# A change to a kernel

A Trainium2 kernel in raw Bass. Each change is traced through the code before it is run; then its result is given, and at the end why.

## The inputs

From the reference program:

~~~python
kernel_name = 'mk_seq_preln_d1_jaxref_r4_a3904e'
_drawn_inputs = setup_inputs
def setup_inputs(seed: int=0):
    np.random.seed(seed)
    _w = jnp.asarray
    def _L0_attn_setup():
        import jax, jax.numpy as jnp
        from jax import lax
        import numpy as np
        B, S, D = (4, 512, 256)
        D_INNER, D_STATE, D_CONV = (512, 16, 4)
        def silu(v):
            return v * jax.nn.sigmoid(v)
        key = jax.random.key(seed)
        ks = jax.random.split(key, 7)
        return {'x': jax.random.normal(ks[0], (B, S, D), jnp.float32), 'w_in': jax.random.normal(ks[1], (D, 2 * D_INNER), jnp.float32) * 0.02, 'conv_w': jax.random.normal(ks[2], (D_INNER, 1, D_CONV), jnp.float32) * 0.1, 'conv_b': jax.random.normal(ks[3], (D_INNER,), jnp.float32) * 0.01, 'w_B': jax.random.normal(ks[4], (D_INNER, D_STATE), jnp.float32) * 0.02, 'w_C': jax.random.normal(ks[5], (D_STATE, D_INNER), jnp.float32) * 0.02, 'w_out': jax.random.normal(ks[6], (D_INNER, D), jnp.float32) * 0.02}
    _L0_attn_in = _L0_attn_setup()
    def _L0_ffn_setup():
        import jax, jax.numpy as jnp
        import numpy as np
        TOP_K = 2
        key = jax.random.key(seed)
        ks = jax.random.split(key, 6)
        B, S, D, E = (8, 1024, 256, 8)
        s = 1.0 / np.sqrt(D)
        return {'x': jax.random.normal(ks[0], (B, S, D), dtype=jnp.float32), 'Wr': jax.random.normal(ks[1], (D, E), dtype=jnp.float32) * s, 'br': jnp.zeros((E,), dtype=jnp.float32), 'W1': jax.random.normal(ks[2], (E, D, D), dtype=jnp.float32) * s, 'b1': jnp.zeros((E, D), dtype=jnp.float32), 'W2': jax.random.normal(ks[3], (E, D, D), dtype=jnp.float32) * s, 'b2': jnp.zeros((E, D), dtype=jnp.float32)}
    _L0_ffn_in = _L0_ffn_setup()
    _d = {'L0_attn_x': _L0_attn_in['x'], 'L0_attn_w_in': _L0_attn_in['w_in'], 'L0_attn_conv_w': _L0_attn_in['conv_w'], 'L0_attn_conv_b': _L0_attn_in['conv_b'], 'L0_attn_w_B': _L0_attn_in['w_B'], 'L0_attn_w_C': _L0_attn_in['w_C'], 'L0_attn_w_out': _L0_attn_in['w_out'], 'L0_ffn_Wr': _L0_ffn_in['Wr'], 'L0_ffn_br': _L0_ffn_in['br'], 'L0_ffn_W1': _L0_ffn_in['W1'], 'L0_ffn_b1': _L0_ffn_in['b1'], 'L0_ffn_W2': _L0_ffn_in['W2'], 'L0_ffn_b2': _L0_ffn_in['b2']}
    _x0 = _d['L0_attn_x']
    _d['L0_attn_x'] = jax.random.normal(jax.random.fold_in(jax.random.key(seed), 1), (8, 1024, 256), dtype=_x0.dtype)
    del _x0
    return _d
def setup_inputs(seed=0):
    import zlib
    import numpy as np
    out = dict(_drawn_inputs(seed))
    spreads = {'L0_ffn_br': (0.0, 0.1), 'L0_ffn_b1': (0.0, 0.8), 'L0_ffn_b2': (0.0, 2.0)}
    factors = {'L0_attn_w_in': 8.0,
     'L0_attn_conv_w': 8.0,
     'L0_attn_conv_b': 8.0,
     'L0_attn_w_B': 8.0,
     'L0_attn_w_C': 8.0,
     'L0_attn_w_out': 8.0,
     'L0_ffn_Wr': 3.65,
     'L0_ffn_W1': 3.131,
     'L0_ffn_W2': 2.772}
    for name, (base, spread) in spreads.items():
        noise = np.random.default_rng([zlib.crc32(name.encode()), seed]).standard_normal(out[name].shape)
        drawn = base * np.exp(spread * noise) if base else spread * noise
        out[name] = jnp.asarray(drawn.astype(out[name].dtype))
    for name, factor in factors.items():
        out[name] = (out[name] * factor).astype(out[name].dtype)
    return out
~~~

## The kernel

This version passes the check below. Parts that the changes do not touch are left out, as marked.

~~~python
from contextlib import ExitStack
import concourse.bass as bass
from concourse import mybir
ALU = mybir.AluOpType
ACT = mybir.ActivationFunctionType
F32 = mybir.dt.float32
F32R = mybir.dt.float32r
U32 = mybir.dt.uint32
P = 128
DECAY, GAIN = 0.9, 0.1
EPS = 1e-5
TOP_K = 2
def build_block(nc, x, w_in, conv_w, conv_b, w_B, w_C, w_out, Wr, br, W1, b1, W2, b2, out):
    B, S, D = x.shape
    DI = w_out.shape[0]
    NST = w_B.shape[1]
    TAPS = conv_w.shape[2]
    E = Wr.shape[1]
    CH = 512
    PER = S // CH
    NC = B * PER
    TT = CH // P
    KD = D // P
    JD = DI // P
    JF = TOP_K * KD
    HALO = TAPS - 1
    REP = P // (2 * NST)
# ... lines 28 to 30 left out
    with ExitStack() as ctx:
        def sb(name, shape, dt=F32):
            return ctx.enter_context(nc.sbuf_tensor(name, shape, dt))
        def sem(name):
            return ctx.enter_context(nc.semaphore(name))
# ... lines 36 to 39 left out
        b_mix = sb("b_mix", [P, JD, P], F32R)
# ... lines 41 to 68 left out
        xn2_hi, xn2_lo = sb("xn2_hi", [P, KD, CH], F32R), sb("xn2_lo", [P, KD, CH], F32R)
        first_tok = sb("first_tok", [P, KD])
        conv = sb("conv", [P, JD, CH + HALO])
        xc_hi, xc_lo = sb("xc_hi", [P, JD, CH], F32R), sb("xc_lo", [P, JD, CH], F32R)
# ... lines 73 to 76 left out
        hid = sb("hid", [P, JF, CH])
        hid_hi, hid_lo = sb("hid_hi", [P, JF, CH], F32R), sb("hid_lo", [P, JF, CH], F32R)
        turn = [ctx.enter_context(nc.psum_tensor(f"turn{k}", [P, CH], F32)) for k in range(KD)]
        tok = [ctx.enter_context(nc.psum_tensor(f"tok{h}", [P, CH], F32)) for h in range(2)]
        blk = [ctx.enter_context(nc.psum_tensor(f"blk{j}", [P, CH], F32)) for j in range(JD)]
# ... lines 82 to 97 left out
        t1_hi, t1_lo = sem("t1_hi"), sem("t1_lo")
        t2_hi, t2_lo = sem("t2_hi"), sem("t2_lo")
# ... lines 100 to 103 left out
        silu_set = sem("silu_set")
        xc_hi_set, xc_lo_set = sem("xc_hi_set"), sem("xc_lo_set")
        z_ready = sem("z_ready")
        gate_set = sem("gate_set")
# ... lines 108 to 112 left out
        mixed = sem("mixed")
        mid_set = sem("mid_set")
        b2_added = sem("b2_added")
        first_set = sem("first_set")
        scored = sem("scored")
        route_step = sem("route_step")
        e_hi, e_lo = sem("e_hi"), sem("e_lo")
        b_sel = sem("b_sel")
        up_ready = sem("up_ready")
        gelu_set = sem("gelu_set")
        g_hi = sem("g_hi")
        g_lo0, g_lo1 = sem("g_lo0"), sem("g_lo1")
        down_ready = sem("down_ready")
        done = sem("done")
        stored = [sem("stored0"), sem("stored1")]
        passed = sem("passed")
        NW = 7 + P // NST
        raw_in, raw_out, raw_c = gate[:], hid[:, 0:JD * D // CH, :], conv[:, 0, 0:DI]
        block = ctx.enter_context(nc.Block())
        def steps(eng, prologue, step, epilogue):
            prologue()
            with eng.Fori(0, NC // 2 - 1) as i:
                step(i * 2, 0, i, True)
                step(i * 2 + 1, 1, i, True)
            step(NC - 2, 0, NC // 2 - 1, False)
            epilogue()
        @block.sync
        def _(sp):
            sp.dma_start(x_in[:], x_t[0]).then_inc(x_loaded, 16)
            sp.dma_start(raw_in.rearrange("p j c -> p (j c)").rearrange("p (k c) -> p k c", k=KD),
                         w_in.rearrange("(k p) c -> p k c", p=P)).then_inc(win_loaded, 16)
            sp.dma_start(tap_w[:], conv_w.rearrange("(j p) o t -> p j (o t)", p=P)).then_inc(w_loaded, 16)
            with nc.allow_non_contiguous_dma(reason="small transposed loads, once"):
                sp.dma_start(tap_b[:], conv_b.rearrange("(j p) -> p j", p=P)).then_inc(w_loaded, 16)
                sp.dma_start(b1_all[:], b1.rearrange("e (k p) -> p e k", p=P)).then_inc(w_loaded, 16)
            sp.dma_start(wb_raw[:], w_B.rearrange("(j p) s -> p j s", p=P)).then_inc(w_loaded, 16)
            for r in range(P // NST):
                sp.dma_start(raw_c[r * NST:(r + 1) * NST, :], w_C).then_inc(w_loaded, 16)
            sp.dma_start(raw_out.rearrange("p h c -> p (h c)").rearrange("p (j c) -> p j c", j=JD),
                         w_out.rearrange("(j p) c -> p j c", p=P)).then_inc(win_loaded, 16)
            sp.dma_start(x_mid[:, 0], x_t[0]).then_inc(res_loaded[0], 16)
            sp.wait_ge(norm1_ready, 1)
            sp.dma_start(x_in[:], x_t[1]).then_inc(x_loaded, 16)
            sp.dma_start(w_router[:], Wr.rearrange("(k p) e -> p k e", p=P)).then_inc(w_loaded, 16)
            sp.dma_start(b_router[:], br.rearrange("(o e) -> o e", o=1)).then_inc(w_loaded, 16)
            sp.dma_start(w1_all[:].rearrange("p e (k d) -> p e k d", k=KD),
                         W1.rearrange("e (k p) d -> p e k d", p=P)).then_inc(e_loaded, 16)
            sp.dma_start(w2_all[:].rearrange("p e (k d) -> p e k d", k=KD),
                         W2.rearrange("e (k p) d -> p e k d", p=P)).then_inc(e_loaded, 16)
            sp.dma_start(b2_all[:], b2.rearrange("(o e) d -> o e d", o=1).broadcast_to([P, E, D])).then_inc(w_loaded, 16)
            sp.dma_start(x_mid[:, 1], x_t[1]).then_inc(res_loaded[1], 16)
            def fetch(c):
                sp.wait_ge(norm1_ready, c)
                sp.dma_start(x_in[:], x_t[c]).then_inc(x_loaded, 16)
            def store(f, q):
                sp.wait_ge(done, f * 2 + 4)
                sp.dma_start(out_t[f], x_mid[:, q]).then_inc(stored[q], 16)
            def refill(c, q, seq):
                sp.wait_ge(stored[q], seq * 16)
                sp.dma_start(x_mid[:, q], x_t[c]).then_inc(res_loaded[q], 16)
            def step(f, q, seq, ahead):
                if ahead:
                    fetch(f + 3)
                store(f, q)
                refill(f + 2, q, seq + 1)
            fetch(2)
            with sp.Fori(0, NC // 2 - 2) as i:
                step(i * 2, 0, i, True)
                step(i * 2 + 1, 1, i, True)
            step(NC - 4, 0, NC // 2 - 2, True)
            step(NC - 3, 1, NC // 2 - 2, False)
            store(NC - 2, 0)
            store(NC - 1, 1)
            for q in range(2):
                sp.wait_ge(stored[q], 16 * (NC // 2))
        @block.gpsimd
        def _(pool):
            nc.gpsimd.memset(minus_half[:], -0.5).then_inc(consts_set, 1)
            nc.gpsimd.memset(ident[:], 0.0).then_inc(consts_set, 1)
            nc.gpsimd.memset(decay[:], DECAY).then_inc(consts_set, 1)
            pool.wait_ge(consts_set, 3)
            nc.gpsimd.affine_select(out=ident[:], in_=ident[:], compare_op=ALU.not_equal, fill=1.0, base=0,
                                    pattern=[[-1, P]], channel_multiplier=1).then_inc(consts_set, 1)
            pool.wait_ge(consts_set, 4)
            def pow1(c):
                pool.wait_ge(stats1_ready, c + 1)
                nc.gpsimd.tensor_tensor(rstd1[:], var_eps1[:], minus_half[:], ALU.pow).then_inc(rstd1_set, 1)
            def norm1(c):
                pool.wait_ge(rstd1_set, c + 1)
                pool.sem_inc(passed, 1)
                for n in range(TT):
                    ins = nc.gpsimd.tensor_scalar(normed[:, n, :], x_in[:, n, :], neg_mean[:, n:n + 1],
                                                  rstd1[:, n:n + 1], ALU.add, ALU.mult)
                ins.then_inc(norm1_ready, 1)
            def pow2(f, h):
                pool.wait_ge(stats2_ready, f * 2 + h + 1)
                n = slice(2 * h, 2 * h + 2)
                nc.gpsimd.tensor_tensor(rstd2[:, n], var_eps2[:, n], minus_half[:, n], ALU.pow).then_inc(rstd2_set, 1)
            def split_conv(a, js):
                for j in js:
                    pool.wait_ge(xc_hi_set, a * JD + j + 1)
                    nc.gpsimd.tensor_tensor(xc_lo[:, j, :], conv[:, j, 0:CH], xc_hi[:, j, :].bitcast(F32),
                                            ALU.subtract).then_inc(xc_lo_set, 1)
            def split_hidden(f):
                for j in range(0, JF, 2):
                    pool.wait_ge(g_hi, f * JF + j + 1)
                    nc.gpsimd.tensor_tensor(hid_lo[:, j, :], hid[:, j, :], hid_hi[:, j, :].bitcast(F32),
                                            ALU.subtract).then_inc(g_lo0, 1)
            def split_y(a):
                for j in range(JD):
                    pool.wait_ge(y_hi_set, a * JD + j + 1)
                    nc.gpsimd.tensor_tensor(y_lo[:, j, :], gate[:, j, :], y_hi[:, j, :].bitcast(F32),
                                            ALU.subtract).then_inc(y_lo_set, 1)
            def add_b2(f, q):
                pool.wait_ge(b_sel, (f - q) * 2 + 4)
                pool.wait_ge(norm2_ready, f * 2 + 2)
                for n in range(TT):
                    ins = nc.gpsimd.tensor_tensor(x_mid[:, q, n, :], x_mid[:, q, n, :], b2_sel[:], ALU.add)
                ins.then_inc(b2_added, 1)
            def prologue():
                pow1(0)
                norm1(0)
                pow1(1)
                pool.wait_ge(turned1, KD)
                norm1(1)
                split_conv(0, range(JD))
                split_y(0)
            def step(f, q, seq, more):
                a = f + 1
                pow2(f, 0)
                split_conv(a, (0, 1))
                pow2(f, 1)
                split_conv(a, (2, 3))
                if more:
                    pow1(a + 1)
                    pool.wait_ge(turned2, f * KD + KD)
                    norm1(a + 1)
                add_b2(f, q)
                split_hidden(f)
                split_y(a)
            def epilogue():
                f = NC - 1
                pow2(f, 0)
                pow2(f, 1)
                add_b2(f, 1)
                split_hidden(f)
            steps(pool, prologue, step, epilogue)
        @block.scalar
        def _(act):
            def hi(dst, src, scale=1.0):
                return nc.scalar.activation(dst, src, ACT.Copy, scale=scale)
            act.wait_ge(win_loaded, 32)
            hi(w_in_hi[:].rearrange("p k c -> p (k c)"), raw_in.rearrange("p j c -> p (j c)")).then_inc(w_hi_set, 1)
            hi(w_out_hi[:].rearrange("p k c -> p (k c)"), raw_out.rearrange("p h c -> p (h c)")).then_inc(w_hi_set, 1)
            act.wait_ge(w_loaded, 16 * NW)
            nc.scalar.activation(state[:, 0, :], raw_c, ACT.Copy, scale=GAIN).then_inc(w_hi_set, 1)
            act.wait_ge(w_hi_set, 3)
            hi(c_mix[:], state[:, 0, :]).then_inc(w_hi_set, 1)
            for r in range(REP):
                hi(b_mix[:, :, 2 * r * NST:(2 * r + 1) * NST], wb_raw[:]).then_inc(w_hi_set, 1)
            def turn1_hi(c):
                for k in range(KD):
                    act.wait_ge(turned1, c * KD + k + 1)
                    hi(xn1_hi[:, k, :], turn[k][:]).then_inc(t1_hi, 1)
            def turn2_hi(f):
                for k in range(KD):
                    act.wait_ge(turned2, f * KD + k + 1)
                    hi(xn2_hi[:, k, :], turn[k][:]).then_inc(t2_hi, 1)
            def first_token(seq):
                act.wait_ge(turned_first, seq + 1)
                for k in range(KD):
                    hi(first_tok[:, k:k + 1], turn[k][:, 0:1]).then_inc(first_set, 1)
            def first_taps(a):
                act.wait_ge(edge_set, a + 1)
                for j in range(JD):
                    act.wait_ge(xp_ready, a * JD + j + 1)
                    nc.scalar.activation(conv[:, j, HALO:HALO + CH], blk[j][:], ACT.Identity, bias=tap_b[:, j:j + 1],
                                         scale=tap_w[:, j, 0:1]).then_inc(tap_first, 1)
            def silu(a, j):
                act.wait_ge(tap_added, a * JD * HALO + (j // 2) * 2 * HALO + 2 * (HALO - 1) + j % 2 + 1)
                nc.scalar.activation(conv[:, j, 0:CH], conv[:, j, 0:CH], ACT.Silu).then_inc(silu_set, 1)
            def silu_hi(a, j):
                act.wait_ge(silu_set, a * JD + j + 1)
                hi(xc_hi[:, j, :], conv[:, j, 0:CH]).then_inc(xc_hi_set, 1)
            def gates(a, j):
                act.wait_ge(z_ready, a * JD + j + 1)
                nc.scalar.activation(gate[:, j, :], blk[j][:], ACT.Silu).then_inc(gate_set, 1)
            def warm(func):
                nc.scalar.activation(unused[:], minus_half[0:1, 0:1], func)
            def choose_w(e, t, which):
                raw, his, scale = ((w1_all, w1_hi, 1.0), (w2_all, w2_hi, 1.0 / TOP_K))[which]
                hi(his[:, t, :], raw[:, bass.ds(e, 1), :].rearrange("p o c -> p (o c)"), scale).then_inc(e_hi, 1)
            def gelus(f):
                for j in range(JF + 1):
                    if j < JF:
                        act.wait_ge(up_ready, f * JF + j + 1)
                        nc.scalar.activation(hid[:, j, :], blk[j][:], ACT.Gelu,
                                             bias=b1_sel[:, j // KD, j % KD:j % KD + 1]).then_inc(gelu_set, 1)
                    if j > 0:
                        act.wait_ge(gelu_set, f * JF + j)
                        hi(hid_hi[:, j - 1, :], hid[:, j - 1, :]).then_inc(g_hi, 1)
            def state_hi(a, qa):
                act.wait_ge(scanned, a + 1)
                hi(state_mix[:], state[:, qa, :]).then_inc(h_hi, 1)
            def y_his(a):
                for j in range(JD):
                    act.wait_ge(y_set, a * JD + j + 1)
                    hi(y_hi[:, j, :], gate[:, j, :]).then_inc(y_hi_set, 1)
# ... lines 321 to 333 left out
            def step(f, q, seq, more):
# ... lines 335 to 352 left out
                if q == 0:
                    act.wait_ge(e_loaded, 32)
                    act.wait_ge(route_step, seq * 3 + 3)
                    act.sem_inc(passed, 1)
                    chosen = []
                    for t in range(TOP_K):
                        chosen.append(nc.scalar.value_load(expert[0:1, t:t + 1], min_val=0, max_val=E - 1))
                        choose_w(chosen[t], t, 0)
                state_hi(a, qa)
                if q == 0:
                    for t in range(TOP_K):
                        choose_w(chosen[t], t, 1)
                    act.wait_ge(b_sel, seq * 4 + 1)
                gelus(f)
                if more:
                    turn1_hi(a + 1)
                y_his(a)
                warm(ACT.Silu)
            def epilogue():
                turn2_hi(NC - 1)
                gelus(NC - 1)
            steps(act, prologue, step, epilogue)
        @block.vector
        def _(dve):
            def lo(dst, src, hi):
                return nc.vector.tensor_tensor(dst, src, hi.bitcast(F32), ALU.subtract)
            dve.sem_inc(done, 2)
            def stats1(c):
                dve.wait_ge(x_loaded, c * 16 + 16)
                for n in range(TT):
                    ins = nc.vector.bn_stats(stats1_t[:, n, :], x_in[:, n, :])
                ins.then_inc(stat1_step, 1)
                if not (isinstance(c, int) and c == 0):
                    dve.wait_ge(norm1_ready, c)
                dve.wait_ge(stat1_step, c * 2 + 1)
                dve.sem_inc(passed, 1)
                for n in range(TT):
                    ins = nc.vector.bn_aggr(mean_var1[:, n, :], stats1_t[:, n, :])
                ins.then_inc(stat1_step, 1)
                dve.wait_ge(stat1_step, c * 2 + 2)
                nc.vector.tensor_scalar(neg_mean[:], mean_var1[:, :, 0], -1.0, None, ALU.mult)
                nc.vector.tensor_scalar(var_eps1[:], mean_var1[:, :, 1], EPS, None, ALU.add).then_inc(stats1_ready, 1)
            def residual(f, q, seq, h):
                if h == 0:
                    dve.wait_ge(res_loaded[q], seq * 16 + 16)
                dve.wait_ge(mixed, f * 2 + h + 1)
                rows = x_mid[:, q, 2 * h:2 * h + 2, :].rearrange("p n d -> p (n d)")
                nc.vector.tensor_tensor(rows, tok[h][:], rows, ALU.add).then_inc(mid_set, 1)
            def stats2(f, q, h, between=(None, None)):
                dve.wait_ge(mid_set, f * 2 + h + 1)
                tiles = (2 * h, 2 * h + 1)
                for n in tiles:
# ... lines 405 to 418 left out
            def norm2(f, q, h):
                dve.wait_ge(rstd2_set, f * 2 + h + 1)
                for n in (2 * h, 2 * h + 1):
                    ins = nc.vector.tensor_scalar(normed[:, n, :], x_mid[:, q, n, :], mean_var2[:, n, 0:1],
                                                  rstd2[:, n:n + 1], ALU.subtract, ALU.mult)
                ins.then_inc(norm2_ready, 1)
            def turn1_lo(c):
                for k in range(KD):
                    dve.wait_ge(t1_hi, c * KD + k + 1)
                    lo(xn1_lo[:, k, :], turn[k][:], xn1_hi[:, k, :]).then_inc(t1_lo, 1)
            def turn2_lo(f):
                for k in range(KD):
                    dve.wait_ge(t2_hi, f * KD + k + 1)
                    lo(xn2_lo[:, k, :], turn[k][:], xn2_hi[:, k, :]).then_inc(t2_lo, 1)
            def tap(a, j, t):
                if t == 1:
                    dve.wait_ge(tap_first, a * JD + j + 1)
                else:
                    dve.wait_ge(tap_added, a * JD * HALO + j // 2 * 2 * HALO + (t - 2) * 2 + j % 2 + 1)
                cols = conv[:, j, HALO - t:HALO - t + CH]
                nc.vector.scalar_tensor_tensor(cols, blk[j][:], tap_w[:, j, t:t + 1], cols, ALU.mult,
                                               ALU.add).then_inc(tap_added, 1)
            def taps(a, pair):
                for t in range(1, TAPS):
                    tap(a, 2 * pair, t)
                    tap(a, 2 * pair + 1, t)
            def hidden_lo(f):
                for j in range(1, JF, 2):
                    dve.wait_ge(g_hi, f * JF + j + 1)
                    lo(hid_lo[:, j, :], hid[:, j, :], hid_hi[:, j, :]).then_inc(g_lo1, 1)
            def edge(c, opens):
                if opens:
                    src = tap_b[:].rearrange("p (j o) -> p j o", o=1).broadcast_to([P, JD, HALO])
                else:
                    src = conv[:, :, CH:CH + HALO]
                if not (isinstance(c, int) and c == 0):
                    dve.wait_ge(xc_lo_set, c * JD)
                nc.vector.tensor_copy(conv[:, :, 0:HALO], src).then_inc(edge_set, 1)
            def scan(a, qa):
                dve.wait_ge(u_ready, a + 1)
                start = 0.0 if qa == 0 else state[:, 0, CH - 1:CH]
                nc.vector.tensor_tensor_scan(state[:, qa, :], decay[:], tok[1][:], start, ALU.mult,
                                             ALU.add).then_inc(scanned, 1)
            def state_lo(a, qa):
                dve.wait_ge(h_hi, a + 1)
                lo(state_mix[P // 2:P, :], state[P // 2:P, qa, :], state_mix[P // 2:P, :]).then_inc(h_lo, 1)
            def ys(a):
                for j in range(JD):
                    dve.wait_ge(c_ready, a * JD + j + 1)
                    nc.vector.tensor_tensor(gate[:, j, :], blk[j][:], gate[:, j, :], ALU.mult).then_inc(y_set, 1)
            def finish(f, q, h):
                dve.wait_ge(down_ready, f * 2 + h + 1)
                dve.wait_ge(b2_added, f + 1)
                rows = x_mid[:, q, 2 * h:2 * h + 2, :].rearrange("p n d -> p (n d)")
                nc.vector.tensor_tensor(rows, tok[h][:], rows, ALU.add).then_inc(done, 1)
            def route(seq):
                dve.wait_ge(scored, seq + 1)
                nc.vector.tensor_tensor(scores[:], tok[0][0:1, 0:E], b_router[:], ALU.add).then_inc(route_step, 1)
                dve.wait_ge(route_step, seq * 3 + 1)
                dve.sem_inc(passed, 1)
                nc.vector.max(best[:], scores[:]).then_inc(route_step, 1)
                dve.wait_ge(route_step, seq * 3 + 2)
                dve.sem_inc(passed, 1)
                nc.vector.max_index(expert[:], best[:], scores[:]).then_inc(route_step, 1)
            def read_choice(seq):
                dve.wait_ge(e_loaded, 32)
                dve.wait_ge(route_step, seq * 3 + 3)
                dve.sem_inc(passed, 1)
                return [nc.vector.value_load(expert[0:1, t:t + 1], min_val=0, max_val=E - 1) for t in range(TOP_K)]
            def choose_w(seq, chosen, which):
                raw, his, los, scale = ((w1_all, w1_hi, w1_lo, 1.0), (w2_all, w2_hi, w2_lo, 1.0 / TOP_K))[which]
                for t, e in enumerate(chosen):
                    dve.wait_ge(e_hi, seq * 4 + which * TOP_K + t + 1)
                    nc.vector.scalar_tensor_tensor(
                        los[:, t, :], raw[:, bass.ds(e, 1), :].rearrange("p o c -> p (o c)"), scale,
                        his[:, t, :].bitcast(F32), ALU.mult, ALU.subtract).then_inc(e_lo, 1)
            def choose_b(seq, chosen):
                for t, e in enumerate(chosen):
                    ins = nc.vector.tensor_copy(b1_sel[:, t, :], b1_all[:, bass.ds(e, 1), :].rearrange("p o k -> p (o k)"))
                ins.then_inc(b_sel, 1)
                nc.vector.tensor_scalar(b2_half[:], b2_all[:, bass.ds(chosen[0], 1), :].rearrange("p o d -> p (o d)"),
                                        1.0 / TOP_K, None, ALU.mult).then_inc(b_sel, 1)
                dve.wait_ge(b_sel, seq * 4 + 2)
                nc.vector.scalar_tensor_tensor(
                    b2_sel[:], b2_all[:, bass.ds(chosen[1], 1), :].rearrange("p o d -> p (o d)"),
                    1.0 / TOP_K, b2_half[:], ALU.mult, ALU.add).then_inc(b_sel, 2)
            def prologue():
                stats1(0)
                dve.wait_ge(w_hi_set, 1)
                lo(w_in_lo[:].rearrange("p k c -> p (k c)"), raw_in.rearrange("p j c -> p (j c)"),
                   w_in_hi[:].rearrange("p k c -> p (k c)")).then_inc(w_lo_set, 1)
                turn1_lo(0)
                dve.wait_ge(w_hi_set, 2)
                lo(w_out_lo[:].rearrange("p k c -> p (k c)"), raw_out.rearrange("p h c -> p (h c)"),
                   w_out_hi[:].rearrange("p k c -> p (k c)")).then_inc(w_lo_set, 1)
                dve.wait_ge(w_hi_set, 4 + REP)
                for r in range(REP):
                    lo(b_mix[:, :, (2 * r + 1) * NST:(2 * r + 2) * NST], wb_raw[:],
                       b_mix[:, :, 2 * r * NST:(2 * r + 1) * NST]).then_inc(w_lo_set, 1)
                for r in (P // 4, 3 * P // 4):
                    rows = slice(r, r + P // 4)
                    lo(c_mix[rows, :], state[rows, 0, :], c_mix[rows, :]).then_inc(w_lo_set, 1)
                edge(0, True)
                stats1(1)
# ... lines 523 to 528 left out
                turn1_lo(1)
                ys(0)
            def step(f, q, seq, more):
                a, qa = f + 1, 1 - q
# ... lines 533 to 536 left out
                tap(a, 2, 2)
                stats2(f, q, 0, (lambda: tap(a, 3, 2), lambda: tap(a, 2, 3)))
                tap(a, 3, 3)
                norm2(f, q, 0)
                residual(f, q, seq, 1)
                stats2(f, q, 1)
                if q == 0:
                    route(seq)
                norm2(f, q, 1)
                if q == 0:
                    chosen = read_choice(seq)
                if more:
                    stats1(a + 1)
                turn2_lo(f)
                if q == 0:
                    choose_w(seq, chosen, 0)
                    choose_b(seq, chosen)
                scan(a, qa)
                state_lo(a, qa)
                if q == 0:
                    choose_w(seq, chosen, 1)
                if more:
                    edge(a + 1, qa == 1)
                hidden_lo(f)
                if more:
                    turn1_lo(a + 1)
                ys(a)
                finish(f, q, 0)
                finish(f, q, 1)
            def epilogue():
                f = NC - 1
                for h in range(2):
                    residual(f, 1, NC // 2 - 1, h)
                    stats2(f, 1, h)
                norm2(f, 1, 0)
                norm2(f, 1, 1)
                turn2_lo(f)
                hidden_lo(f)
                finish(f, 1, 0)
                finish(f, 1, 1)
            steps(dve, prologue, step, epilogue)
        @block.tensor
        def _(pe):
            mm = nc.tensor.matmul
            def turns(tiles, sem_out):
                for k in range(KD):
                    for t in tiles:
                        ins = nc.tensor.transpose(turn[k][:, t * P:(t + 1) * P], normed[:, t, k * P:(k + 1) * P],
                                                  ident[:])
                    if sem_out is not None:
                        ins.then_inc(sem_out, 1)
                return ins
            def turns1(c):
                pe.wait_ge(norm1_ready, c + 1)
                turns(range(TT), turned1)
            def project(j, whi, wlo, his, los, los_ready, c, sem_out):
                dst = blk[j][:]
                for k in range(KD):
                    mm(dst, whi(k), his(k), start=(k == 0), stop=False)
                    mm(dst, wlo(k), his(k), start=False, stop=False)
                for k in range(KD):
                    if los_ready is not None:
                        pe.wait_ge(los_ready, c * KD + k + 1)
                    ins = mm(dst, whi(k), los(k), start=False, stop=(k == KD - 1))
                ins.then_inc(sem_out, 1)
            def in_proj(a, j, part, sem_out):
                cols = slice(part * DI + j * P, part * DI + (j + 1) * P)
                project(j, lambda k: w_in_hi[:, k, cols], lambda k: w_in_lo[:, k, cols],
                        lambda k: xn1_hi[:, k, :], lambda k: xn1_lo[:, k, :],
                        t1_lo if part == 0 and j == 0 else None, a, sem_out)
            def xp(a):
                pe.wait_ge(t1_hi, a * KD + KD)
                for j in range(JD):
                    if not (isinstance(a, int) and a == 0):
                        pe.wait_ge(y_set, a * JD - JD + j + 1)
                    in_proj(a, j, 0, xp_ready)
            def z(a, j):
                pe.wait_ge(tap_added, a * JD * HALO + (j // 2) * 2 * HALO + 2 * (HALO - 1) + j % 2 + 1)
                in_proj(a, j, 1, z_ready)
            def up(f, q, seq, to_turn):
                pe.wait_ge(t2_hi, f * KD + KD)
                for j in range(JF):
                    if q == 0 and j % KD == 0:
                        pe.wait_ge(e_lo, seq * 4 + j // KD + 1)
                    if not (isinstance(f, int) and f == NC - 1):
                        pe.wait_ge(gate_set, f * JD + JD + j + 1)
                    t, m = j // KD, j % KD
                    project(j, lambda k: w1_hi[:, t, k * D + m * P:k * D + (m + 1) * P],
                            lambda k: w1_lo[:, t, k * D + m * P:k * D + (m + 1) * P],
                            lambda k: xn2_hi[:, k, :], lambda k: xn2_lo[:, k, :], t2_lo if j == 0 else None, f, up_ready)
                    if j == 2 and to_turn is not None:
                        turns1(to_turn)
            def tokens(h, j, last, his, los, whi, wlo):
                for n in range(2):
                    rows = slice((2 * h + n) * P, (2 * h + n + 1) * P)
                    dst = tok[h][:, n * D:(n + 1) * D]
                    mm(dst, his[:, j, rows], whi, start=(j == 0 and n == 0), stop=False, skip_group_check=True)
                    mm(dst, his[:, j, rows], wlo, start=False, stop=False, skip_group_check=True)
                    ins = mm(dst, los[:, j, rows], whi, start=False, stop=(last and n == 1), skip_group_check=True)
                return ins
            def down(f, h):
                for j in range(JF):
                    if h == 0:
                        pe.wait_ge((g_lo0, g_lo1)[j % 2], f * (JF // 2) + j // 2 + 1)
                    t, cols = j // KD, slice(j % KD * D, (j % KD + 1) * D)
                    ins = tokens(h, j, j == JF - 1, hid_hi, hid_lo, w2_hi[:, t, cols], w2_lo[:, t, cols])
                ins.then_inc(down_ready, 1)
            def out_proj(f, h):
                pe.wait_ge(done, f * 2 + h + 1)
                for j in range(JD):
                    if h == 0:
                        pe.wait_ge(y_lo_set, f * JD + j + 1)
                    ins = tokens(h, j, j == JD - 1, y_hi, y_lo, w_out_hi[:, j, :], w_out_lo[:, j, :])
                ins.then_inc(mixed, 1)
            def state_in(a):
                for part, ready in ((xc_hi, xc_hi_set), (xc_lo, xc_lo_set)):
                    for j in range(JD):
                        pe.wait_ge(ready, a * JD + j + 1)
                        ins = mm(tok[1][:], b_mix[:, j, :], part[:, j, :], start=(part is xc_hi and j == 0),
                                 stop=(part is xc_lo and j == JD - 1))
                ins.then_inc(u_ready, 1)
            def state_out(a):
                pe.wait_ge(h_lo, a + 1)
                for j in range(JD):
                    if not (isinstance(a, int) and a == 0):
                        pe.wait_ge(gelu_set, (a - 1) * JF + j + 1)
                    mm(blk[j][:], c_mix[:, j * P:(j + 1) * P], state_mix[:], start=True,
                       stop=True).then_inc(c_ready, 1)
            def prologue():
                pe.wait_ge(consts_set, 4)
                turns1(0)
                pe.wait_ge(w_lo_set, 1)
                xp(0)
                for j in range(JD):
                    z(0, j)
                pe.wait_ge(w_lo_set, 4 + REP)
                state_in(0)
                turns1(1)
                pe.wait_ge(gate_set, JD)
                state_out(0)
            def step(f, q, seq, more):
                a = f + 1
                xp(a)
                out_proj(f, 0)
                out_proj(f, 1)
                z(a, 0)
                z(a, 1)
                pe.wait_ge(norm2_ready, f * 2 + 1)
                ins = turns(range(2), None)
                if q == 0:
                    ins.then_inc(turned_first, 1)
                z(a, 2)
                if q == 0:
                    pe.wait_ge(first_set, seq * KD + KD)
                    for k in range(KD):
                        ins = mm(tok[0][0:1, 0:E], first_tok[:, k:k + 1], w_router[:, k, :], start=(k == 0),
                                 stop=(k == KD - 1))
                    ins.then_inc(scored, 1)
                z(a, 3)
                pe.wait_ge(norm2_ready, f * 2 + 2)
                turns(range(2, TT), turned2)
                state_in(a)
                up(f, q, seq, a + 1 if more else None)
                state_out(a)
                if q == 0:
                    pe.wait_ge(e_lo, seq * 4 + 4)
                down(f, 0)
                down(f, 1)
            def epilogue():
                f = NC - 1
                out_proj(f, 0)
                out_proj(f, 1)
                pe.wait_ge(norm2_ready, 2 * NC)
                turns(range(TT), turned2)
                pe.wait_ge(y_set, NC * JD)
                up(f, 1, None, None)
                down(f, 0)
                down(f, 1)
            steps(pe, prologue, step, epilogue)
_INS = ["L0_attn_x", "L0_attn_w_in", "L0_attn_conv_w", "L0_attn_conv_b", "L0_attn_w_B", "L0_attn_w_C",
        "L0_attn_w_out", "L0_ffn_Wr", "L0_ffn_br", "L0_ffn_W1", "L0_ffn_b1", "L0_ffn_W2", "L0_ffn_b2"]
def kernel(**inputs):
    import numpy as _np
    import concourse.bacc as _bacc
    from concourse import mybir as _mybir
    from concourse.bass_utils import run_bass_kernel_spmd as _run
    nc = _bacc.Bacc("TRN2", target_bir_lowering=False, num_devices=1)
    arrays, args = {}, []
    for name in _INS:
        a = _np.ascontiguousarray(inputs[name])
        arrays[f"in_{name}"] = a
        args.append(nc.dram_tensor(f"in_{name}", a.shape, _mybir.dt.from_np(a.dtype), kind="ExternalInput").ap())
    shape = inputs["L0_attn_x"].shape
    args.append(nc.dram_tensor("out_0", shape, F32, kind="ExternalOutput").ap())
# ... lines 731 to 734 left out
~~~

## The check

Each version is built for the chip and then run in the instruction-level simulator with its race detector on. The run must end, and the outputs must be finite and agree with the reference within bounds. A version can fail by a data race, a semaphore race, a deadlock, NaN or inf, wrong values, a read of memory that it has not written, or a refusal by the build. The simulator fills memory that was never written with NaN and refuses most reads of bytes that still belong to an earlier tile. The race detector takes semaphore waits and drains, with what follows from them, as order. Queue order serves between TensorE's matmuls and transposes, except in the row-tile case below; on another engine it does not order a compute instruction's write after an earlier compute instruction's read, whatever the distance. It also counts as data races, when nothing orders them, two engines on one PSUM bank and 32-partition quadrant, reads included; two matmuls from different row tiles of one tiling mode into one bank and quadrant; and two Pool instructions in which different Q7 cores both read or both write the same 16 partitions, the cores being counted from each operand's start partition. A wait on an engine's compute instruction covers its earlier compute instructions. Most reads of SBUF or PSUM bytes last written under another tensor's name are refused, padding included.

## Change 1, to the kernel above

~~~diff
--- before.py
+++ after.py
@@ -121,7 +121,7 @@
         up_ready = sem("up_ready")
         gelu_set = sem("gelu_set")
         g_hi = sem("g_hi")
-        g_lo0, g_lo1 = sem("g_lo0"), sem("g_lo1")
+        g_lo = sem("g_lo")
         down_ready = sem("down_ready")
         done = sem("done")
         stored = [sem("stored0"), sem("stored1")]
@@ -213,11 +213,6 @@
                     pool.wait_ge(xc_hi_set, a * JD + j + 1)
                     nc.gpsimd.tensor_tensor(xc_lo[:, j, :], conv[:, j, 0:CH], xc_hi[:, j, :].bitcast(F32),
                                             ALU.subtract).then_inc(xc_lo_set, 1)
-            def split_hidden(f):
-                for j in range(0, JF, 2):
-                    pool.wait_ge(g_hi, f * JF + j + 1)
-                    nc.gpsimd.tensor_tensor(hid_lo[:, j, :], hid[:, j, :], hid_hi[:, j, :].bitcast(F32),
-                                            ALU.subtract).then_inc(g_lo0, 1)
             def split_y(a):
                 for j in range(JD):
                     pool.wait_ge(y_hi_set, a * JD + j + 1)
@@ -243,19 +238,17 @@
                 split_conv(a, (0, 1))
                 pow2(f, 1)
                 split_conv(a, (2, 3))
+                add_b2(f, q)
                 if more:
                     pow1(a + 1)
                     pool.wait_ge(turned2, f * KD + KD)
                     norm1(a + 1)
-                add_b2(f, q)
-                split_hidden(f)
                 split_y(a)
             def epilogue():
                 f = NC - 1
                 pow2(f, 0)
                 pow2(f, 1)
                 add_b2(f, 1)
-                split_hidden(f)
             steps(pool, prologue, step, epilogue)
         @block.scalar
         def _(act):
@@ -364,9 +357,9 @@
                         choose_w(chosen[t], t, 1)
                     act.wait_ge(b_sel, seq * 4 + 1)
                 gelus(f)
+                y_his(a)
                 if more:
                     turn1_hi(a + 1)
-                y_his(a)
                 warm(ACT.Silu)
             def epilogue():
                 turn2_hi(NC - 1)
@@ -443,9 +436,9 @@
                     tap(a, 2 * pair, t)
                     tap(a, 2 * pair + 1, t)
             def hidden_lo(f):
-                for j in range(1, JF, 2):
+                for j in range(JF):
                     dve.wait_ge(g_hi, f * JF + j + 1)
-                    lo(hid_lo[:, j, :], hid[:, j, :], hid_hi[:, j, :]).then_inc(g_lo1, 1)
+                    lo(hid_lo[:, j, :], hid[:, j, :], hid_hi[:, j, :]).then_inc(g_lo, 1)
             def edge(c, opens):
                 if opens:
                     src = tap_b[:].rearrange("p (j o) -> p j o", o=1).broadcast_to([P, JD, HALO])
@@ -485,17 +478,17 @@
                 dve.wait_ge(route_step, seq * 3 + 3)
                 dve.sem_inc(passed, 1)
                 return [nc.vector.value_load(expert[0:1, t:t + 1], min_val=0, max_val=E - 1) for t in range(TOP_K)]
-            def choose_w(seq, chosen, which):
+            def choose_w(seq, chosen, t, which):
                 raw, his, los, scale = ((w1_all, w1_hi, w1_lo, 1.0), (w2_all, w2_hi, w2_lo, 1.0 / TOP_K))[which]
-                for t, e in enumerate(chosen):
-                    dve.wait_ge(e_hi, seq * 4 + which * TOP_K + t + 1)
-                    nc.vector.scalar_tensor_tensor(
-                        los[:, t, :], raw[:, bass.ds(e, 1), :].rearrange("p o c -> p (o c)"), scale,
-                        his[:, t, :].bitcast(F32), ALU.mult, ALU.subtract).then_inc(e_lo, 1)
-            def choose_b(seq, chosen):
+                dve.wait_ge(e_hi, seq * 4 + which * TOP_K + t + 1)
+                nc.vector.scalar_tensor_tensor(
+                    los[:, t, :], raw[:, bass.ds(chosen[t], 1), :].rearrange("p o c -> p (o c)"), scale,
+                    his[:, t, :].bitcast(F32), ALU.mult, ALU.subtract).then_inc(e_lo, 1)
+            def choose_b1(seq, chosen):
                 for t, e in enumerate(chosen):
                     ins = nc.vector.tensor_copy(b1_sel[:, t, :], b1_all[:, bass.ds(e, 1), :].rearrange("p o k -> p (o k)"))
                 ins.then_inc(b_sel, 1)
+            def choose_b2(seq, chosen):
                 nc.vector.tensor_scalar(b2_half[:], b2_all[:, bass.ds(chosen[0], 1), :].rearrange("p o d -> p (o d)"),
                                         1.0 / TOP_K, None, ALU.mult).then_inc(b_sel, 1)
                 dve.wait_ge(b_sel, seq * 4 + 2)
@@ -545,23 +538,27 @@
                 norm2(f, q, 1)
                 if q == 0:
                     chosen = read_choice(seq)
-                if more:
-                    stats1(a + 1)
+                if q == 0:
+                    choose_w(seq, chosen, 0, 0)
                 turn2_lo(f)
                 if q == 0:
-                    choose_w(seq, chosen, 0)
-                    choose_b(seq, chosen)
+                    choose_w(seq, chosen, 1, 0)
+                    choose_b1(seq, chosen)
                 scan(a, qa)
+                if q == 0:
+                    choose_b2(seq, chosen)
                 state_lo(a, qa)
-                if q == 0:
-                    choose_w(seq, chosen, 1)
                 if more:
                     edge(a + 1, qa == 1)
+                    stats1(a + 1)
+                if q == 0:
+                    for t in range(TOP_K):
+                        choose_w(seq, chosen, t, 1)
                 hidden_lo(f)
+                ys(a)
+                finish(f, q, 0)
                 if more:
                     turn1_lo(a + 1)
-                ys(a)
-                finish(f, q, 0)
                 finish(f, q, 1)
             def epilogue():
                 f = NC - 1
@@ -589,23 +586,24 @@
             def turns1(c):
                 pe.wait_ge(norm1_ready, c + 1)
                 turns(range(TT), turned1)
-            def project(j, whi, wlo, his, los, los_ready, c, sem_out):
+            def project(j, whi, wlo, his, los, ready, c, sem_out):
                 dst = blk[j][:]
                 for k in range(KD):
+                    if ready is not None:
+                        pe.wait_ge(ready[0], c * KD + k + 1)
                     mm(dst, whi(k), his(k), start=(k == 0), stop=False)
                     mm(dst, wlo(k), his(k), start=False, stop=False)
                 for k in range(KD):
-                    if los_ready is not None:
-                        pe.wait_ge(los_ready, c * KD + k + 1)
+                    if ready is not None:
+                        pe.wait_ge(ready[1], c * KD + k + 1)
                     ins = mm(dst, whi(k), los(k), start=False, stop=(k == KD - 1))
                 ins.then_inc(sem_out, 1)
             def in_proj(a, j, part, sem_out):
                 cols = slice(part * DI + j * P, part * DI + (j + 1) * P)
                 project(j, lambda k: w_in_hi[:, k, cols], lambda k: w_in_lo[:, k, cols],
                         lambda k: xn1_hi[:, k, :], lambda k: xn1_lo[:, k, :],
-                        t1_lo if part == 0 and j == 0 else None, a, sem_out)
+                        (t1_hi, t1_lo) if part == 0 and j == 0 else None, a, sem_out)
             def xp(a):
-                pe.wait_ge(t1_hi, a * KD + KD)
                 for j in range(JD):
                     if not (isinstance(a, int) and a == 0):
                         pe.wait_ge(y_set, a * JD - JD + j + 1)
@@ -613,8 +611,7 @@
             def z(a, j):
                 pe.wait_ge(tap_added, a * JD * HALO + (j // 2) * 2 * HALO + 2 * (HALO - 1) + j % 2 + 1)
                 in_proj(a, j, 1, z_ready)
-            def up(f, q, seq, to_turn):
-                pe.wait_ge(t2_hi, f * KD + KD)
+            def up(f, q, seq):
                 for j in range(JF):
                     if q == 0 and j % KD == 0:
                         pe.wait_ge(e_lo, seq * 4 + j // KD + 1)
@@ -623,9 +620,8 @@
                     t, m = j // KD, j % KD
                     project(j, lambda k: w1_hi[:, t, k * D + m * P:k * D + (m + 1) * P],
                             lambda k: w1_lo[:, t, k * D + m * P:k * D + (m + 1) * P],
-                            lambda k: xn2_hi[:, k, :], lambda k: xn2_lo[:, k, :], t2_lo if j == 0 else None, f, up_ready)
-                    if j == 2 and to_turn is not None:
-                        turns1(to_turn)
+                            lambda k: xn2_hi[:, k, :], lambda k: xn2_lo[:, k, :],
+                            (t2_hi, t2_lo) if j == 0 else None, f, up_ready)
             def tokens(h, j, last, his, los, whi, wlo):
                 for n in range(2):
                     rows = slice((2 * h + n) * P, (2 * h + n + 1) * P)
@@ -637,7 +633,7 @@
             def down(f, h):
                 for j in range(JF):
                     if h == 0:
-                        pe.wait_ge((g_lo0, g_lo1)[j % 2], f * (JF // 2) + j // 2 + 1)
+                        pe.wait_ge(g_lo, f * JF + j + 1)
                     t, cols = j // KD, slice(j % KD * D, (j % KD + 1) * D)
                     ins = tokens(h, j, j == JF - 1, hid_hi, hid_lo, w2_hi[:, t, cols], w2_lo[:, t, cols])
                 ins.then_inc(down_ready, 1)
@@ -648,12 +644,14 @@
                         pe.wait_ge(y_lo_set, f * JD + j + 1)
                     ins = tokens(h, j, j == JD - 1, y_hi, y_lo, w_out_hi[:, j, :], w_out_lo[:, j, :])
                 ins.then_inc(mixed, 1)
-            def state_in(a):
-                for part, ready in ((xc_hi, xc_hi_set), (xc_lo, xc_lo_set)):
-                    for j in range(JD):
-                        pe.wait_ge(ready, a * JD + j + 1)
-                        ins = mm(tok[1][:], b_mix[:, j, :], part[:, j, :], start=(part is xc_hi and j == 0),
-                                 stop=(part is xc_lo and j == JD - 1))
+            def state_in_hi(a):
+                for j in range(JD):
+                    pe.wait_ge(xc_hi_set, a * JD + j + 1)
+                    mm(tok[1][:], b_mix[:, j, :], xc_hi[:, j, :], start=(j == 0), stop=False)
+            def state_in_lo(a):
+                for j in range(JD):
+                    pe.wait_ge(xc_lo_set, a * JD + j + 1)
+                    ins = mm(tok[1][:], b_mix[:, j, :], xc_lo[:, j, :], start=False, stop=(j == JD - 1))
                 ins.then_inc(u_ready, 1)
             def state_out(a):
                 pe.wait_ge(h_lo, a + 1)
@@ -670,7 +668,8 @@
                 for j in range(JD):
                     z(0, j)
                 pe.wait_ge(w_lo_set, 4 + REP)
-                state_in(0)
+                state_in_hi(0)
+                state_in_lo(0)
                 turns1(1)
                 pe.wait_ge(gate_set, JD)
                 state_out(0)
@@ -681,26 +680,31 @@
                 out_proj(f, 1)
                 z(a, 0)
                 z(a, 1)
+                if q == 1:
+                    z(a, 2)
                 pe.wait_ge(norm2_ready, f * 2 + 1)
                 ins = turns(range(2), None)
                 if q == 0:
                     ins.then_inc(turned_first, 1)
-                z(a, 2)
-                if q == 0:
+                    z(a, 2)
                     pe.wait_ge(first_set, seq * KD + KD)
                     for k in range(KD):
                         ins = mm(tok[0][0:1, 0:E], first_tok[:, k:k + 1], w_router[:, k, :], start=(k == 0),
                                  stop=(k == KD - 1))
                     ins.then_inc(scored, 1)
                 z(a, 3)
+                pe.wait_ge(mid_set, f * 2 + 2)
+                state_in_hi(a)
                 pe.wait_ge(norm2_ready, f * 2 + 2)
                 turns(range(2, TT), turned2)
-                state_in(a)
-                up(f, q, seq, a + 1 if more else None)
+                state_in_lo(a)
+                up(f, q, seq)
                 state_out(a)
                 if q == 0:
                     pe.wait_ge(e_lo, seq * 4 + 4)
                 down(f, 0)
+                if more:
+                    turns1(a + 1)
                 down(f, 1)
             def epilogue():
                 f = NC - 1
@@ -709,7 +713,7 @@
                 pe.wait_ge(norm2_ready, 2 * NC)
                 turns(range(TT), turned2)
                 pe.wait_ge(y_set, NC * JD)
-                up(f, 1, None, None)
+                up(f, 1, None)
                 down(f, 0)
                 down(f, 1)
             steps(pe, prologue, step, epilogue)
~~~

### Trace

1. Hunks in order.
- Semaphores: `g_lo0, g_lo1` become `g_lo`.
- Pool: `split_hidden` is removed from step and epilogue. `add_b2` moves before `pow1`/`norm1` (x_mid, b2_sel).
- ACT: `y_his(a)` moves before `turn1_hi(a + 1)`.
- DVE `hidden_lo`: all four j, on `g_lo`.
- DVE `choose_w` handles one t per call; `choose_b` is split into `choose_b1` and `choose_b2`.
- DVE step: first W1 choice before `turn2_lo`, second after; b2 after `scan`; `stats1(a+1)` after `edge`; W2 choices after that; `ys` and `finish(.,0)` before `turn1_lo`.
- PE `project`: per-k hi waits; the waits in `xp` and `up` are dropped, and so is `turns1` inside `up`.
- PE `down`: waits on `g_lo`.
- PE `state_in` is split into hi and lo. In step, `z(a,2)` comes earlier for q=1, `wait_ge(mid_set, f*2+2)` and `state_in_hi` come before the second transposes, and `turns1(a+1)` sits between the two downs.

2. `g_lo` counts. Four increments per chunk (JF=4), all from DVE in order. At f=0, `down` waits for 1..4; at f=5, 21..24; at f=15 (NC=16), 61..64. `hidden_lo(15)` in the epilogue raises it to 64. Only one engine increments it, and no name `g_lo0` or `g_lo1` remains in a printed line. The DVE operands are SBUF tensors with legal shapes, as the odd j already had.

3. Does hid or hid_lo lose an order with Pool gone? ACT `gelus(f)` overwrites hid after `up_ready`. PE issues `up(f)` after `down(f-1)`, which waited for every g_lo, so the DVE reads are over. hid_hi is read by DVE and by PE `down(f-1)`, and `up_ready` covers both. DVE rewrites hid_lo after `finish(f-1,.,1)` waited on `down_ready`. Closed.

4. `add_b2` early. For f=0 and f=1 it waits b_sel 4; for f=2, 8. Four come per seq: 1+1+2. The 4 comes from `choose_b2`, after `scan`. `scan` needs u_ready, hence xc_lo_set, which Pool's `split_conv` raised earlier in its own step. No cycle. x_mid was read by norm2, covered by norm2_ready 2f+2; `finish` still waits b2_added f+1. The next b2_sel write comes after those finishes.

5. Moved `stats1(a+1)`. At f=0 it is stats1(2), with x_loaded 48. The load needs `norm1_ready` 2, set in the prologue. At f=5 it is stats1(7): `fetch(7)` lies in SP's step 4 and needs norm1_ready 7, given by Pool in step 4. It precedes SP's `store(4)`. Its predecessor `store(3)` needs only finish(3). `dve.wait_ge(norm1_ready, c)` protects neg_mean and var_eps1. Pool `pow1` waits stats1_ready; PE does not wait for norm1 until after `down(f,0)`. `down(f,0)` needs hidden_lo, which follows stats1 without needing norm1(a+1). No cycle.

6. normed and the turn banks. Pool `norm1(a+1)` waits turned2 (f+1)*KD, so PE has read normed. `turns1(a+1)` waits norm1_ready a+2, then writes turn[0] and turn[1]. Their last readers are turn2_hi and turn2_lo; `up` waited both at j=0 for k=0 and 1, before `down`. The following chunk's `turns(range(2), None)` comes after `xp`, which waits for all t1_hi and t1_lo. DVE writes normed again in norm2 after turn1_lo, which follows t1_hi and so turned1. Closed.

7. Does ACT/DVE/PE form a ring at the tail? PE: state_out, down(0), turns1, down(1). DVE: hidden_lo, ys, finish 0, turn1_lo, finish 1. ACT: gelus, y_his, turn1_hi. ys needs c_ready, before down. y_his needs y_set. finish 0 needs down_ready 2f+1. turn1_hi needs turned1; turn1_lo follows. down(1) needs nothing from turn1_lo. The old DVE order, turn1_lo before ys, would block with ACT's new one; the new order agrees throughout.

8. First W1 choice before `turn2_lo`. DVE waits e_hi 4seq+1. ACT gives it after route_step 3seq+3 and after its unprinted lines. If those include turn2_hi, it needs turned2, for which PE needs norm2_ready 2f+2 (already issued by DVE) and nothing of turn2_lo. PE `up` then waits e_lo 4seq+1, t2_hi, t2_lo, and at j=2 e_lo 4seq+2, in DVE's order. ACT's second W1 choice precedes state_hi, and DVE's precedes scan. W2: ACT after state_hi, DVE after state_lo and stats1. e_lo reaches 4seq+4 before down. w1_lo and w2_lo were last read by PE before DVE's previous finish. gelus wait b_sel 4seq+1 from choose_b1. Closed.

9. tok[1] and the early `state_in_hi`. tok[1] holds out_proj(f,1), read by residual h=1, which gives mid_set 2f+2. PE waits exactly that: 2 at f=0, 12 at f=5, 30 at f=14. DVE reaches it needing mixed 2f+2 and the taps and pow2 before it, none needing a later PE step. The group stays open while transposes write the turn banks; the Trainium skill's PSUM page limits the clearing of `has_written` to the bank and quadrants written, so the sum survives. The lo matmuls use start=False and end with u_ready. `down(f,1)` overwrites tok[1] after h_lo, hence after scan. For tok[0], the router result is read before route_step, and e_lo follows it.

10. Early xc_hi wait. PE now needs xc_hi_set a*4+4 before turned2. That is safe if ACT issues silu_hi(a,3) before turn2_hi(f). silu_hi itself waits only silu_set, and silu only tap_added, which DVE supplies before residual h=1. No printed line makes it wait for turned2.

11. `z(a,2)` for q=1 waits tap_added a*12+11, the increment of tap(a,2,3). That tap is passed as `between` to stats2(f,q,0), whose body is partly left out; it precedes tap(a,3,3) and norm2 in DVE's order and needs nothing from the delayed transposes. blk[2] has then been read by all three taps and by first_taps. gate[:,2] was last read by Pool's split_y, covered by y_lo_set in out_proj.

12. Per-k waits. xp(a), j=0: t1_hi 2a+1, 2a+2, then t1_lo 2a+1, 2a+2; later j need none. `up` is the same with t2. A k=1 ACT write to xn1_hi[:,1] does not touch the k=0 slice being read, and ACT reads turn[1] while PE writes blk. `up(f, 1, None)` never uses seq because q=1. y_his earlier rewrites y_hi after y_set, well after out_proj(f) gave mixed. Closed.

13. No printed access lacks an order. The riskiest new access is `state_in_hi` into tok[1], closed by `pe.wait_ge(mid_set, f * 2 + 2)`. What remains is a possible deadlock through ACT's unprinted order, with nothing printed in its favour. The forecast is a pass.

Verdict before the run: it passes the check (chance of passing: 83 in 100).

### Result

The version passed the check.

## Why change 1 passed

A near version failed with a data race:

~~~text
PsumBankConflict: PSUM bank conflict (core 0): PE WRITE(tok1) and the earlier DVE READ(tok1) both use PSUM bank 3, partitions 0-31, and nothing orders them: the earlier instruction is DVE instruction #73 and engine PE is only synchronized with DVE instructions through #72.
Prior Instruction I-1017 : DVE TensorTensor wait:S[mixed]>=R[DVE_tmp_1014] out=[dt.float32@x_mid_set+512:[[2048, 128], [1, 512]]] in=[dt.float32@tok1_set:[[512, 128], [1, 512]], dt.float32@x_mid_set+512:[[2048, 128], [1, 512]]] op=AluOpType.add  update:S[mid_set]++1
[cut]
~~~

From that version to this one:

~~~diff
--- before.py
+++ after.py
@@ -694,4 +694,5 @@
                     ins.then_inc(scored, 1)
                 z(a, 3)
+                pe.wait_ge(mid_set, f * 2 + 2)
                 state_in_hi(a)
                 pe.wait_ge(norm2_ready, f * 2 + 2)
~~~

The easiest place to break is `tok[1]`. DVE's `residual(f, q, seq, 1)` reads the result of `out_proj(f, 1)` there, and `state_in_hi(a)` then overwrites it with `start=(j == 0)`. Before the change, all of `state_in(a)` followed `pe.wait_ge(norm2_ready, f * 2 + 2)`. DVE raises that value after the residual, so the wait covered the read. The change hoists the hi half above that wait. The only nearby norm2 wait before it is `f * 2 + 1`, raised by `norm2(f, q, 0)`, the block directly before the residual in DVE's order.

`pe.wait_ge(mid_set, f * 2 + 2)` replaces the lost cover. `mid_set` rises twice per chunk, so PE waits for 2 at f=0 and 30 at f=14, each raised by the second residual itself.

The near version lacks only that line. Its message names PE's write of tok1 against DVE #73, a TensorTensor reading `tok1_set` with `update:S[mid_set]++1`, while PE is synchronized only through #72, likely the last instruction of `norm2(f, q, 0)`.

The deciding rule comes from the check and the message: two engines on one bank and quadrant need an order. The Trainium skill's PSUM page says such overlap raises `PSUM_COLLISION` on trn2. Neither version's behaviour on a chip was run.

The trace in hindsight. The forecast was right. Step 9 decided it: it found the early write to `tok[1]`, counted `mid_set` as 2, 12 and 30 at f=0, 5 and 14, and showed that DVE can reach the residual without PE's later work. Step 10 rested on the left-out ACT lines (whether `silu_hi(a, 3)` precedes `turn2_hi(f)`), and step 8 partly did too; step 11 rested on the partly left-out `stats2`. The simulator's pass settles that these orders give no deadlock there.

To carry over. When part of a PSUM accumulation is hoisted above a semaphore wait, find the other engine's last read of that bank and check that a wait still in front of the first hoisted matmul reaches that read, not merely the instruction before it.
